# A change to a kernel

A Trainium2 kernel in Tile. Each change is traced through the code before it is run; then its result is given, and at the end why.

## The inputs

The reference program's inputs, by name, type and shape:

~~~text
x: float32 [8, 256, 512]
ctx_2048: float32 [8, 256, 512]
g_xattn: float32 [2]
g_ffn: float32 [2]
L0_xattn_w: float32 [512]
L0_xattn_u: float32 [512]
L0_ffn_W1: float32 [2048, 512]
L0_ffn_W2: float32 [512, 2048]
L0_ffn_W3: float32 [2048, 512]
L1_xattn_time_decay: float32 [512]
L1_xattn_time_first: float32 [512]
L1_ffn_gate_w: float32 [8, 512]
L1_ffn_w1: float32 [8, 1024, 512]
L1_ffn_w2: float32 [8, 512, 1024]
L1_ffn_w3: float32 [8, 1024, 512]
~~~

## The kernel

This version passes the check below. Parts that the changes do not touch are left out, as marked.

~~~python
from contextlib import ExitStack
import concourse.bass as bass
import concourse.tile as tile
from concourse import mybir
from concourse._compat import with_exitstack
from concourse.masks import make_identity
FP = mybir.dt.float32
U32 = mybir.dt.uint32
I32 = mybir.dt.int32
AF = mybir.ActivationFunctionType
ALU = mybir.AluOpType
AX = mybir.AxisListType
PSUM = bass.MemoryType.PSUM
DRAM = bass.MemoryType.DRAM
P = 128
T = 256
NS = 8
NT = NS * T
NB = T // P
D = 512
DC = D // P
TG = 512
NG = 4
H0 = 2048
HH = 1024
KC = HH // P
NE = 8
EPS = 1e-5
NEG = -1e38
JITTER2 = 0.02
MOST = 69.0
PARTS = ((0, 256), (256, 336))
CAP = 592
BLOCKS = -(-CAP // P)
EARLY = (6, 7)
ROW = D + 4
NOBODY = 60000.0
# ... lines 38 to 58 left out
):
    nc = tc.nc
    const = ctx.enter_context(tc.tile_pool(name="const", bufs=1))
    work = ctx.enter_context(tc.tile_pool(name="work", bufs=2))
    small = ctx.enter_context(tc.tile_pool(name="small", bufs=2))
    dram = ctx.enter_context(tc.tile_pool(name="dram", bufs=1, space=DRAM))
    ps_gl = ctx.enter_context(tc.tile_pool(name="ps_gl", bufs=3, space=PSUM))
    ps_o = ctx.enter_context(tc.tile_pool(name="ps_o", bufs=3, space=PSUM))
    ps_st = ctx.enter_context(tc.tile_pool(name="ps_st", bufs=2, space=PSUM))
    def v4(name, shape=(P, DC, T)):
        return work.tile(list(shape), FP, tag="v4", name=name, bufs=35)
    def u2(shape, name):
        return work.tile(shape, FP, tag="u2", name=name, bufs=16)
    def h1(width, name):
        return work.tile([P, width], FP, tag="h1", name=name, bufs=17)
    def flat(ap):
        return ap.rearrange("p a t -> p (a t)")
    def run(bg, n):
        for _ in range(n):
            for step in bg:
                if step is None:
                    break
            else:
                return
    def chain(*gens):
        for gen in gens:
            yield from gen
    def take(gen):
        for _ in gen:
            pass
# ... lines 89 to 91 left out
    LATER = 1e9
    SLACK = 0.8
    def pe(width, n=1, bank=False):
        return "P", n * max(0.28, 0.00169 * width), bank
    def dve(width, slope=1.0):
        return "V", 0.09 + 0.00105 * slope * width, False
    def act(width, slope=1.0):
        return "A", 0.2 + 0.0008 * slope * width, False
    POWER = ("G", 0.8, False)
    def pool(width):
        return "G", 0.2 + 0.0024 * width, False
    def dma(length):
        return "D", length, False
    class Line:
        def __init__(self, *gens, first=False):
            self.gen = chain(*gens)
            self.at = clock["P"]
            self.bank = None
            self.first = first
            lines.insert(sum(line.first for line in lines) if first else len(lines), self)
            self.go_on()
        def go_on(self):
            self.op = next((op for op in self.gen if op is not None), None)
            if self.op is None:
                lines.remove(self)
        def starts(self):
            return max(self.waits(), clock[self.op[0]])
        def waits(self):
            return max(self.at, min(banks) if self.op[2] else 0.0)
        def write(self):
            engine, length, bank = self.op
            end = self.starts() + length
            if bank:
                self.bank = banks.index(min(banks))
                banks[self.bank] = LATER
            elif self.bank is not None:
                banks[self.bank] = end
                self.bank = None
            clock[engine] = end
            self.at = end + 0.16
            self.go_on()
    def fill():
        while True:
            ready = [(line.starts(), i) for i, line in enumerate(lines) if line.op[0] != "P"]
            if not ready or min(ready)[0] >= clock["P"]:
                return
            lines[min(ready)[1]].write()
    def finish(line):
        while line in lines:
            if line.starts() >= LATER:
                next(other for other in lines if other.bank is not None).write()
            else:
                line.write()
    def product(length, write):
        for line in [*lines]:
            while line in lines and line.op[0] == "P" and line.waits() + SLACK <= clock["P"]:
                line.write()
        write()
        clock["P"] += length
        fill()
    queue = dram.tile([NE * NT, ROW], FP, name="queue")
# ... lines 153 to 155 left out
    def load_x(s):
        x[s] = v4(f"x{s}")
        nc.sync.dma_start(out=x[s], in_=x_in[:, :, s * T : (s + 1) * T])
    def load_ctx(l, s):
        t = v4(f"c{l}_{s}")
        nc.sync.dma_start(out=t, in_=ctx_in[:, :, s * T : (s + 1) * T])
        return t
    def load_first():
        x[0], t = v4("x0"), v4("c0_0")
        for b in range(NB):
            bs = slice(b * P, (b + 1) * P)
            nc.sync.dma_start(out=x[0][:, :, bs], in_=x_in[:, :, bs])
            nc.sync.dma_start(out=t[:, :, bs], in_=ctx_in[:, :, bs])
        return t
    def new_w13(name):
        return tuple(
            [[v4(f"{t}_{name}_{i}{j}", (P, 2, D)) for j in range(2)] for i in range(2)] for t in ("w1", "w3")
        )
    def new_w2(name):
        return [v4(f"w2_{name}_{j}", (P, 2, D)) for j in range(KC // 2)]
    def fill_w13(tiles, *srcs):
        for j in range(2):
            for t, src in zip(tiles, srcs):
                for i in range(2):
                    nc.sync.dma_start(
                        out=t[i][j],
                        in_=src[i * 2 * P : (i + 1) * 2 * P, j * D : (j + 1) * D].rearrange("(c p) h -> p c h", p=P),
                    )
        return tiles
    def fill_w2(tiles, src):
        for j, t in enumerate(tiles):
            dma = nc.sync.dma_start(
                out=t, in_=src[j * 2 * P : (j + 1) * 2 * P, :].rearrange("(k p) d -> p k d", p=P)
            )
        return dma
    def w13_of(w, c, k):
        return w[c // 2][k // 4][:, c % 2, k % 4 * P : (k % 4 + 1) * P]
    def w2_of(w, k):
        return w[k // 2][:, k % 2, :]
    def load_const(src, shape, name):
        t = const.tile(shape, FP, tag=name, name=name)
        nc.scalar.dma_start(out=t, in_=src)
        return t
    first_ctx = load_first()
    w2h = [new_w2(n) for n in "ab"]
    turned = dram.tile([H0, D], FP, name="turned")
    def by_kj(ap, i):
        return ap.rearrange("(k j i) d -> i k j d", j=8, i=16)[i]
# ... lines 204 to 213 left out
    def constant(shape, name, dt=FP):
        return const.tile(shape, dt, tag=name, name=name)
# ... lines 216 to 223 left out
    before = constant([P, P], "before")
# ... lines 225 to 241 left out
    def clear_queues():
        for e in range(NE):
            with tc.issue_after(latest_load[0].ins):
                nc.sync.dma_start(
                    out=queue[e * NT : e * NT + BLOCKS * P, :].rearrange("(b p) d -> p b d", p=P),
                    in_=empty.to_broadcast([P, BLOCKS, ROW]),
                )
            yield
# ... lines 250 to 272 left out
    def centre_gate():
        yield pe(NE, DC, True)
        ps = ps_st.tile([P, NE], FP, tag="st", name="gate_mean")
        for c in range(DC):
            nc.tensor.matmul(ps, lhsT=mean_m, rhs=gate[:, c, :], start=(c == 0), stop=(c == DC - 1))
        yield dve(DC * 80)
        for c in range(DC):
            nc.vector.tensor_tensor(gate[:, c, :], gate[:, c, :], ps, ALU.subtract)
        yield
    def layernorm(src, dst, name):
        n = src.shape[-1]
        yield dve(2 * n)
        s2 = u2([P, 2, n], f"s2_{name}")
        s1 = s2[:, 0, :]
# ... lines 287 to 291 left out
        mean = ps_st.tile([P, 1, n], FP, tag="st", name=f"mean_{name}")
# ... lines 293 to 307 left out
        var = ps_st.tile([P, n // P], FP, tag="st", name=f"var_{name}")
# ... lines 309 to 313 left out
        rs = small.tile([P, n // P], FP, tag="rs", name=f"rs_{name}", bufs=4)
# ... lines 315 to 319 left out
        rstd = ps_st.tile([P, 1, n], FP, tag="st", name=f"rstd_{name}")
# ... lines 321 to 325 left out
    def wkv(l, s, cx=None):
        if cx is None:
            cx = load_ctx(l, s)
        k = v4(f"k{l}_{s}")
        yield from layernorm(x[s], k, f"k{l}_{s}")
        for hf in range(2):
            cs = slice(2 * hf, 2 * hf + 2)
            one = (decayed_max, bounded)[l]
            yield from one(f"{l}_{s}_{hf}", 2 * hf, k[:, cs, :], cx[:, cs, :], x[s][:, cs, :])
    first_k = v4("k0_0")
    carry = {}
    def first_norm(b):
        bs = slice(b * P, (b + 1) * P)
        yield from layernorm(x[0][:, :, bs], first_k[:, :, bs], f"k0_0_{b}")
    def first_wkv(b, hf):
        bs = slice(b * P, (b + 1) * P)
        cs = slice(2 * hf, 2 * hf + 2)
        yield from decayed_max(
            f"0_0_{hf}_{b}", 2 * hf, first_k[:, cs, bs], first_ctx[:, cs, bs], x[0][:, cs, bs], carry, b < NB - 1
        )
    def attend(l, own, vv, p, den, xx):
        n = 2 * xx.shape[-1]
        num = own
        def upper():
            yield pool(n)
            nc.gpsimd.tensor_tensor(num, own, vv, ALU.mult)
            yield pool(n)
            nc.gpsimd.tensor_tensor(num, num, p, ALU.add)
        line = Line(upper(), first=True)
# ... lines 355 to 363 left out
    def decayed_max(name, c0, kk, vv, xx, carry=None, more=False):
        width = kk.shape[-1]
        old = carry.get(c0) if carry else None
        yield dve(160)
        o, a2, e2, ev, p, q = (u2([P, 2, width + 1], f"{n}_{name}") for n in ("o", "a2", "e2", "ev", "p", "q"))
        dd = u2([P, 2, width], f"dd_{name}")
        nc.vector.memset(a2[:, :, 0:1], 0.0)
        if old is None:
            nc.vector.memset(o[:, :, 0:1], NEG)
            for t in (e2, ev):
                nc.vector.memset(t[:, :, 0:1], 0.0)
        else:
            for i, t in enumerate((o, e2, ev)):
                nc.scalar.copy(t[:, :, 0:1], old[:, i, :, :])
        for j in range(2):
            yield dve(width, 2.0)
            nc.vector.tensor_tensor_scan(
                o[:, j, 1:], wcol[0][:, c0 + j : c0 + j + 1].to_broadcast([P, width]), kk[:, j, :],
                NEG if old is None else old[:, 0, j, :], ALU.add, ALU.max,
            )
        yield dve(2 * width)
        nc.vector.tensor_tensor(dd, kk, o[:, :, :width], ALU.subtract)
        yield
        for j in range(2):
# ... lines 388 to 408 left out
        if more:
            carry[c0] = small.tile([P, 3, 2, 1], FP, tag="carry", name=f"carry_{name}")
            for i, t in enumerate((o, q, p)):
                nc.scalar.copy(carry[c0][:, i, :, :], t[:, :, width:])
        yield
        den = e2[:, :, :width]
# ... lines 415 to 417 left out
    def bounded(name, c0, kk, vv, xx):
        yield dve(100)
        e1, e2, ev = (u2([P, 2, T], f"{n}_{name}") for n in ("e1", "e2", "ev"))
        p, q = (u2([P, 2, T + 1], f"{n}_{name}") for n in "pq")
        nc.vector.memset(q[:, :, 0:1], 1.0)
        nc.vector.tensor_copy(p[:, :, 0:1], vv[:, :, 0:1])
# ... lines 424 to 442 left out
    def transform(mat, i, scale):
        yield pe(D)
        w = w2_of(w2h[i // KC], i % KC)
        ps = ps_o.tile([P, D], FP, tag="o", name=f"fw_{i}")
        nc.tensor.matmul(ps, lhsT=mat, rhs=w, start=True, stop=True)
        yield act(D)
        nc.scalar.activation(w, ps, AF.Copy, scale=scale)
    def fwht_kj():
        for i in range(16):
            yield from transform(hadm, i, 1.0)
            if i % 4 == 3:
                lo = i - 3
                for m in range(lo, i + 1):
                    nc.sync.dma_start(out=by_kj(turned, m), in_=w2_of(w2h[m // KC], m % KC))
            yield
    latest_load = [None]
    def fwht_i():
        for h in range(2):
            latest_load[0] = fill_w2(w2h[h], turned[h * HH : (h + 1) * HH, :])
        return [chain(*(transform(had16, k, 0.5 / H0 ** 0.5) for k in range(j, 16, 2))) for j in range(2)]
    def dispatch(s):
        stats = small.tile([P, NB, 6], FP, tag="stats", name=f"stats_{s}")
        stat = small.tile([P, NB, 2], FP, tag="stat", name=f"stat_{s}")
        rs = small.tile([P, NB, 1], FP, tag="rs_t", name=f"rs_t_{s}")
        shift = small.tile([P, NB, 1], FP, tag="shift", name=f"shift_{s}")
        xts = []
        for b in range(NB):
            yield pe(P, DC, True)
            tp = ps_st.tile([P, D], FP, tag="st", name=f"xt_{s}_{b}")
            for c in range(DC):
                nc.tensor.transpose(tp[:, c * P : (c + 1) * P], x[s][:, c, b * P : (b + 1) * P], ident)
            yield act(D)
            xt = u2([P, D], f"xr_{s}_{b}")
            nc.scalar.copy(xt, tp)
            r0 = (s * NB + b) * P
            nc.sync.dma_start(out=out[r0 : r0 + P, :], in_=xt)
# ... lines 479 to 487 left out
        lg_ps = ps_st.tile([P, NB, NE], FP, tag="st", name=f"lg_{s}")
        for b in range(NB):
            for c in range(DC):
                nc.tensor.matmul(
                    lg_ps[:, b, :],
                    lhsT=x[s][:, c, b * P : (b + 1) * P],
# ... lines 494 to 498 left out
        def full(name):
            return small.tile([P, NB, NE], FP, tag=name, name=f"{name}_{s}")
        def col(name):
            return small.tile([P, NB, 1], FP, tag=name, name=f"{name}_{s}")
        def wide(t):
            return t.to_broadcast([P, NB, NE])
        def each(t):
            return t.rearrange("p (o e) -> p o e", o=1).to_broadcast([P, NB, NE])
# ... lines 507 to 509 left out
        meta = small.tile([P, NB, 4], FP, tag="meta", name=f"meta_{s}")
# ... lines 511 to 514 left out
        nc.vector.scalar_tensor_tensor(shift, stat[:, :, 0:1], -1.0, rs, ALU.mult, ALU.mult)
        nc.vector.tensor_copy(meta[:, :, 0], token[:, s * NB : (s + 1) * NB])
        for r in range(2):
            yield dve(5 * 100)
# ... lines 519 to 522 left out
            if r == 0:
                nc.vector.tensor_copy(meta[:, :, 1:2], sm)
            nc.vector.tensor_tensor(oh[r], each(rank), wide(sm), ALU.is_equal)
            yield dve(3 * 100)
            nc.vector.tensor_tensor(fac, ab, wide(mx), ALU.max)
            nc.vector.tensor_tensor(df, wide(mx), lg, ALU.subtract)
            nc.vector.scalar_tensor_tensor(fac, fac, JITTER2, df, ALU.mult, ALU.is_ge)
            yield act(16)
# ... lines 531 to 534 left out
            nc.vector.reciprocal(sm, sm)
            nc.vector.tensor_scalar(meta[:, :, 2 + r : 3 + r], sm, tgf_half, None, ALU.mult)
            if r == 0:
                nc.vector.scalar_tensor_tensor(lg, oh[0], -1e30, lg, ALU.mult, ALU.add)
# ... lines 539 to 543 left out
        n_ps = ps_st.tile([P, NB, NE], FP, tag="st", name=f"n_{s}")
        nc.tensor.matmul(n_ps, lhsT=before, rhs=sel, start=True, stop=False)
        nc.tensor.matmul(n_ps, lhsT=ones, rhs=taken, start=False, stop=True)
        yield dve(16)
        nc.vector.tensor_tensor(pos, n_ps, each(home), ALU.add)
# ... lines 549 to 553 left out
        for r in range(2):
            nc.vector.tensor_tensor(oh[r], oh[r], pos, ALU.mult)
            nc.vector.tensor_reduce(sm, oh[r], AX.X, ALU.add)
            pl = small.tile([P, NB], U32, tag=f"pl{r}", name=f"pl{r}_{s}")
# ... lines 558 to 560 left out
        for b in range(NB):
            yield act(D, 1.4)
            row = u2([P, ROW], f"row_{s}_{b}")
            nc.scalar.activation(row[:, :D], xts[b], AF.Identity, scale=rs[:, b, :], bias=shift[:, b, :])
            nc.gpsimd.tensor_copy(row[:, D:ROW], meta[:, b, :])
            for r in range(2):
                yield "G", 2.8, False
                nc.gpsimd.indirect_dma_start(
                    out=queue[:, :],
# ... lines 570 to 574 left out
    def hidden(xn, w1, w3, k, width, name, t=None, both=None):
        if both is not None:
            gp, lp = both[:, 0, :], both[:, 1, :]
        elif 2 * width <= 512:
            both = ps_gl.tile([P, 2, width], FP, tag="gl", name=f"gl_{name}")
            gp, lp = both[:, 0, :], both[:, 1, :]
        else:
            gp = ps_gl.tile([P, width], FP, tag="gl", name=f"gp_{name}")
            lp = ps_gl.tile([P, width], FP, tag="gl", name=f"lp_{name}")
        for ps, w in ((gp, w1), (lp, w3)):
            for c in range(DC):
                nc.tensor.matmul(ps, lhsT=w13_of(w, c, k), rhs=xn(c)[:, :width], start=(c == 0), stop=(c == DC - 1))
        if t is None:
            t = h1(width, f"t_{name}")
        nc.scalar.activation(t, gp, AF.Tanh, scale=0.5)
        nc.vector.scalar_tensor_tensor(t, t, 1.0, gp, ALU.add, ALU.mult)
        nc.vector.tensor_tensor(t, t, lp, ALU.mult)
        return t
    def unit(xn, w1, w3, k, width, name, t, both=None):
        if both is None:
            both = ps_gl.tile([P, 2, width], FP, tag="gl", name=f"gl_{name}")
        gp, lp = both[:, 0, :], both[:, 1, :]
        def write(ps, w):
            for c in range(DC):
                nc.tensor.matmul(ps, lhsT=w13_of(w, c, k), rhs=xn(c)[:, :width], start=(c == 0), stop=(c == DC - 1))
        for ps, w in ((gp, w1), (lp, w3)):
            product(pe(width, DC)[1], lambda: write(ps, w))
        def gated():
            yield act(width)
            nc.scalar.activation(t, gp, AF.Tanh, scale=0.5)
            yield dve(width)
            nc.vector.scalar_tensor_tensor(t, t, 1.0, gp, ALU.add, ALU.mult)
            yield dve(width)
            nc.vector.tensor_tensor(t, t, lp, ALU.mult)
        return gated()
    xns = {}
    def first_ffn_norm(b):
        bs = slice(b * P, (b + 1) * P)
        yield from layernorm(x[0][:, :, bs], xns[0][:, :, bs], f"f_0_{b}")
    def ffn_norm(s):
        xns[s] = v4(f"xn_{s}")
        yield from layernorm(x[s], xns[s], f"f_{s}")
    def first_ffn_hidden(rest, fw):
        hs = [h1(T, f"t_f0_{k}") for k in range(2 * KC)]
        units = []
        for b in range(NB):
            bs = slice(b * P, (b + 1) * P)
            if b:
                fw = [Line(part) for part in fw]
            for k in range(0, 2 * KC, 2):
                for line in units[-6:-4] if len(units) >= 6 else []:
                    finish(line)
                ps = ps_gl.tile([P, 4, P], FP, tag="gl", name=f"gl_f0_{k}_{b}")
                gated = [
                    unit(
                        lambda c: xns[0][:, c, bs], *w13[j // KC], j % KC, P, f"f0_{j}_{b}", hs[j][:, bs],
                        ps[:, 2 * (j % 2) : 2 * (j % 2) + 2, :],
                    )
# ... lines 633 to 635 left out
            if b < NB - 1:
                finish(rest)
        for part in fw:
            finish(part)
        return hs, units[-2 * KC :]
    def ffn_hidden(s):
        hs, units = [], []
        for k in range(2 * KC):
            if k >= 3:
                finish(units[k - 3])
            hs.append(h1(T, f"t_f{s}_{k}"))
            gated = unit(lambda c: xns[s][:, c, :], *w13[k // KC], k % KC, T, f"f{s}_{k}", hs[k])
            units.append(Line(gated, first=True))
        return hs, units
    def ffn_out(s, hs, units):
        def update(c, o):
            yield dve(T)
            nc.vector.scalar_tensor_tensor(
                x[s][:, c, :], o, tgf[:, 0:1], x[s][:, c, :], ALU.mult, ALU.add
            )
        def write(c, o, k0):
            for k in range(k0, k0 + 4):
                nc.tensor.matmul(
                    o, lhsT=w2_of(w2h[k // KC], k % KC)[:, c * P : (c + 1) * P], rhs=hs[k],
                    start=(k == 0), stop=(k == 2 * KC - 1),
                )
        updates = []
        for c in range(DC):
            if c >= 3:
                finish(updates[c - 3])
            o = ps_o.tile([P, T], FP, tag="o", name=f"o_f{s}_{c}")
            for k in range(0, 2 * KC, 4):
                for line in units[k : k + 4]:
                    finish(line)
                product(pe(T, 4)[1], lambda: write(c, o, k))
            updates.append(Line(update(c, o), first=True))
        return updates
    experts = {}
    def new_expert(name):
        return (*new_w13(name), new_w2(name))
    def fill_expert(tiles, e):
        fill_w13(tiles, w1T[e], w3T[e])
        fill_w2(tiles[2], w2T[e])
        return tiles
    def load_expert(e):
        experts[e] = fill_expert(new_expert(f"e{e}"), e)
    def unpack(e, mt, n, name):
        who = small.tile([P, n], U32, tag="who", name=f"who_{name}", bufs=9)
        nc.gpsimd.tensor_copy(who, mt[:, :, 0])
        wt, wb = (small.tile([P, n], FP, tag=t, name=f"{t}_{name}", bufs=9) for t in ("wt", "wb"))
        first = float(NE - e)
        nc.vector.scalar_tensor_tensor(wt, mt[:, :, 1], first, mt[:, :, 2], ALU.is_equal, ALU.mult)
        nc.vector.scalar_tensor_tensor(wb, mt[:, :, 1], first, mt[:, :, 3], ALU.not_equal, ALU.mult)
        nc.vector.tensor_tensor(wt, wt, wb, ALU.add)
        return who, wt
    def turn(r, dsts, name, rows=P):
        yield pe(P, DC, True)
        tp = ps_st.tile([P, DC, P], FP, tag="st", name=f"rt_{name}")
        for c in range(DC):
            nc.tensor.transpose(tp[:, c, :rows], r[:rows, c * P : (c + 1) * P], ident[:rows, :rows])
        yield act(D)
        for dst, cs in dsts:
            nc.scalar.copy(dst, tp[:, cs, :rows])
    parts, metas, halves, sums = {}, {}, {}, {}
    def prepare(e, i):
        lo, width = PARTS[i]
        name = f"{e}_{i}"
        n = -(-width // P)
        mt = small.tile([P, n, 4], FP, tag="mt", name=f"mt_{name}", bufs=9)
# ... lines 705 to 707 left out
        yield dve(300)
        metas[name] = unpack(e, mt, n, f"e{name}")
        per = DC if DC * width <= DC * T else 2
        tiles = [v4(f"q_{name}_{j}") for j in range(DC // per)]
        views = [
            t.rearrange("p c t -> p (c t)")[:, : per * width].rearrange("p (c t) -> p c t", c=per)
# ... lines 714 to 716 left out
        for b in range(n):
            rows = min(P, width - b * P)
            bs = slice(b * P, b * P + rows)
            r = u2([P, D], f"r_{name}_{b}")
            nc.sync.dma_start(out=r[:rows, :], in_=queue[r0 + b * P : r0 + b * P + rows, :D])
            yield dma(3.0)
            dsts = [(v[:, :, bs], slice(j * per, (j + 1) * per)) for j, v in enumerate(views)]
            yield from turn(r, dsts, f"{name}_{b}", rows)
            yield
        parts[name] = lambda c: views[c // per][:, c % per, :]
        halves[name] = views
    def old_rows(who, b, end, name):
        g = u2([P, D], f"g_{name}")
        nc.gpsimd.indirect_dma_start(
            out=g, out_offset=None, in_=out[:end, :],
            in_offset=bass.IndirectOffsetOnAxis(ap=who[:, b : b + 1], axis=0),
            bounds_check=end - 1, oob_is_err=False,
        )
        return g
    def new_rows(who, b, g, end):
        nc.gpsimd.indirect_dma_start(
            out=out[:end, :],
            out_offset=bass.IndirectOffsetOnAxis(ap=who[:, b : b + 1], axis=0),
            in_=g, in_offset=None, bounds_check=end - 1, oob_is_err=False,
        )
    def compute(weights, xq, wt, g, width, name, bg=iter(()), n=0, leave=None):
        w1, w3, w2 = weights
        blocks = [(b, min(P, width - b * P)) for b in range(len(g))]
        ys = [ps_o.tile([P, D], FP, tag="o", name=f"y_{name}_{b}") for b, _ in blocks]
        ts = []
        def add(k, b, rows):
            nc.tensor.matmul(
                ys[b][:rows, :], lhsT=ts[k][:, b * P : b * P + rows], rhs=w2_of(w2, k),
                start=(k == 0), stop=(k == KC - 1),
            )
        for k in range(KC):
            t = None if width <= T else u2([P, width], f"t_{name}_{k}")
            ts.append(hidden(xq, w1, w3, k, width, f"{name}_{k}", t))
            if k > 0 and leave is None:
                for block in blocks:
                    add(k - 1, *block)
            run(bg, n)
        for b, rows in blocks:
            for k in range(KC - 1 if leave is None else 0, KC):
                add(k, b, rows)
            if leave is not None:
                weigh(g[b], ys[b], wt, b, rows)
                leave(b)
        if leave is None:
            for b, rows in blocks:
                weigh(g[b], ys[b], wt, b, rows)
    HALF = PARTS[1][1] // 2
    def sum_weights(e, last=False):
        sums[e] = []
        for n, w in zip("13", experts[e]):
            (a11, a21), (a12, a22) = w
            s1, s2, s4 = (v4(f"s{i}_{n}_{e}", (P, 2, D)) for i in (1, 2, 4))
            sums[e].append((a11, a12, a22, s1, s2, a21, s4))
            nc.vector.tensor_tensor(s1, a21, a22, ALU.add)
            yield
            nc.vector.tensor_tensor(s2, s1, a11, ALU.subtract)
            yield
            nc.vector.tensor_tensor(s4, a12, s2, ALU.subtract)
            yield
        if last:
            last_sum(e)
    def last_sum(e):
        for a11, *_, s3, _ in sums[e]:
            nc.vector.tensor_tensor(s3, a11, s3, ALU.subtract)
    def sum_tokens(name):
        b1, b2 = halves[name]
        (b11, b12), (b21, b22) = ((b[:, :, :HALF], b[:, :, HALF:]) for b in (b1, b2))
        t1, t2, t3, t4 = (
            t[:, i, :, :] for t in (u2([P, 2, 2, HALF], f"ta_{name}"), u2([P, 2, 2, HALF], f"tb_{name}")) for i in range(2)
        )
        nc.vector.tensor_tensor(t1, b12, b11, ALU.subtract)
        nc.vector.tensor_tensor(t2, b22, t1, ALU.subtract)
        nc.vector.tensor_tensor(t3, b22, b12, ALU.subtract)
        nc.vector.tensor_tensor(t4, b21, t2, ALU.subtract)
        sums[name] = b11, b21, b22, t1, t2, t3, t4
        yield
    def compute_paired(e, tokens, wt, g, name, leave=None):
        w2 = experts[e][2]
        width = 2 * HALF
        blocks = [(b, min(P, width - b * P)) for b in range(len(g))]
        ys = [ps_o.tile([P, D], FP, tag="o", name=f"y_{name}_{b}") for b, _ in blocks]
        b11, b21, b22, t1, t2, t3, t4 = tokens
        ts = {}
        def add(k, b, rows):
            nc.tensor.matmul(
                ys[b][:rows, :], lhsT=ts[k][:, b * P : b * P + rows], rhs=w2_of(w2, k),
                start=(k == 0), stop=(k == KC - 1),
            )
        def product(ps, to, k, weights, toks):
            for c in range(2):
                nc.tensor.matmul(
                    ps[:, to, :], lhsT=weights[:, c, k * P : (k + 1) * P], rhs=toks[:, c, :],
                    start=(c == 0), stop=(c == 1),
                )
        def twice(t):
            return t.to_broadcast([P, 2, HALF])
        def six(k, n):
            a11, a12, a22, s1, s2, s3, s4 = sums[e][n]
            r = u2([P, 4, HALF], f"h{n}_{name}_{k}")
            ps = ps_gl.tile([P, 3, HALF], FP, tag="gl", name=f"pa{n}_{name}_{k}")
            product(ps, 0, k, a11, b11)
            product(ps, 1, k, a12, b21)
            product(ps, 2, k, s2, t2)
            nc.scalar.copy(r[:, 1, :], ps[:, 0, :])
            nc.vector.tensor_tensor(r[:, 0:4:3, :], ps[:, 1:3, :], twice(r[:, 1:2, :]), ALU.add)
            yield
            ps = ps_gl.tile([P, 3, HALF], FP, tag="gl", name=f"pb{n}_{name}_{k}")
            product(ps, 0, k, s1, t1)
            product(ps, 1, k, s3, t3)
            product(ps, 2, k, s4, b22)
            nc.vector.tensor_tensor(r[:, 1:3, :], ps[:, 0:2, :], twice(r[:, 3:4, :]), ALU.add)
            nc.vector.tensor_tensor(r[:, 3, :], ps[:, 1, :], r[:, 1, :], ALU.add)
# ... lines 834 to 836 left out
        def put(n):
            for _ in range(min(n, len(late))):
                add(*late.pop(0))
        for k in range(KC // 2):
            last = k == KC // 2 - 1
            rs = []
            for n in range(2):
                both = six(k, n)
                next(both)
                put(2 * n if not last else 0)
                rs.append(next(both))
            put(2 if not last else 0)
            ps = ps_gl.tile([P, 2, HALF], FP, tag="gl", name=f"pc_{name}_{k}")
            for n in range(2):
                product(ps, n, k, sums[e][n][2], t4)
            put(len(late))
            for n in range(2):
                nc.vector.tensor_tensor(rs[n][:, 2, :], ps[:, n, :], rs[n][:, 2, :], ALU.add)
            t = u2([P, 4, HALF], f"t_{name}_{k}")
            nc.scalar.activation(t, rs[0], AF.Tanh, scale=0.5)
            nc.vector.scalar_tensor_tensor(rs[0], t, 1.0, rs[0], ALU.add, ALU.mult)
            nc.vector.tensor_tensor(rs[1], rs[0], rs[1], ALU.mult)
            for i, j in enumerate((k, k + 4)):
                ts[j] = rs[1][:, 2 * i : 2 * i + 2, :].rearrange("p a t -> p (a t)")
            if leave is None:
                late += [(j, b, rows) for j in (k, k + 4) for b, rows in blocks]
        put(len(late))
        for b, rows in blocks:
            if leave is not None:
                for i in range(KC):
                    add(i // 2 + i % 2 * 4, b, rows)
            weigh(g[b], ys[b], wt, b, rows)
            if leave is not None:
                leave(b)
    def weigh(g, y, wt, b, rows):
        nc.vector.scalar_tensor_tensor(
            g[:rows, :], y[:rows, :], wt[:rows, b : b + 1], g[:rows, :], ALU.mult, ALU.add
        )
    def expert_part(weights, xq, meta, width, name, bg, n, needed=None, last=False):
        who, wt = meta
        blocks = range(-(-width // P))
        g = [old_rows(who, b, NT, f"{name}_{b}") for b in blocks]
        if needed is None:
            compute(weights, xq, wt, g, width, name, bg, n)
        else:
            paired = weights in sums
            if paired and weights not in EARLY:
                last_sum(weights)
            done = (lambda b: new_rows(who, b, g[b], NT)) if last else None
            with tc.If(needed > 0):
                if paired:
                    with tc.manual_schedule(engines={mybir.EngineType.PE}):
                        compute_paired(weights, sums[name], wt, g, name, done)
                else:
                    compute(experts[weights], xq, wt, g, width, name, leave=done)
        if not last:
            for b in blocks:
                new_rows(who, b, g[b], NT)
    def early_part(e, leaving):
        w1, w3, w2 = experts[e]
        end = NT - T
        name = f"{e}_0"
        who, wt = metas[name]
        blocks = range(PARTS[0][1] // P)
        g = []
        ys = [ps_o.tile([P, D], FP, tag="o", name=f"y_{name}_{b}") for b in blocks]
        ts, units = [], []
        def add(k):
            for b in blocks:
                nc.tensor.matmul(
                    ys[b], lhsT=ts[k][:, b * P : (b + 1) * P], rhs=w2_of(w2, k), start=(k == 0), stop=(k == KC - 1)
                )
        def leave(b):
            yield dve(D)
            weigh(g[b], ys[b], wt, b, P)
            new_rows(who, b, g[b], end)
        for k in range(KC):
            if k >= 3:
                finish(units[k - 3])
            ts.append(h1(T, f"t_{name}_{k}"))
            units.append(Line(unit(parts[name], w1, w3, k, T, f"{name}_{k}", ts[k]), first=True))
            if k > 0:
                finish(units[k - 1])
                product(pe(D, 2)[1], lambda: add(k - 1))
            if k == 2:
                for line in leaving:
                    finish(line)
                g += [old_rows(who, b, end, f"{name}_{b}") for b in blocks]
        finish(units[-1])
        product(pe(D, 2)[1], lambda: add(KC - 1))
        return [Line(leave(b), first=True) for b in blocks]
    gap = constant([P, NE], "gap")
    def early_gap():
        yield pe(NE, 1, True)
        n_ps = ps_st.tile([P, NE], FP, tag="st", name="n_early")
        nc.tensor.matmul(n_ps, lhsT=ones, rhs=taken[:, 0, :], start=True, stop=True)
        yield dve(4 * 100)
        nc.vector.memset(gap, 0.0)
        for e in EARLY:
            nc.vector.tensor_scalar(
                gap[:, e : e + 1], n_ps[:, e : e + 1], -1.0, float(PARTS[0][1]), ALU.mult, ALU.add
            )
        nc.vector.tensor_scalar(gap, gap, 0.0, None, ALU.max)
        yield dma(12.0)
    xns[0] = v4("xn_0")
    norm = [first_norm(b) for b in range(NB)]
    half = [[first_wkv(b, hf) for hf in range(2)] for b in range(NB)]
    norm_f = [first_ffn_norm(b) for b in range(NB)]
    fw = fwht_kj()
    with tc.manual_schedule(engines={mybir.EngineType.PE, mybir.EngineType.Activation, mybir.EngineType.DVE}):
        take(norm[0])
        for hf in (0, 1, 0):
            run(half[0][hf], 1)
        set_up()
        run(half[0][1], 1)
        for n, hf in ((4, 0), (2, 0), (2, 1), (2, 0), (2, 1)):
            run(fw, n)
            run(half[0][hf], 1)
            run(norm[1], 1)
        take(fw)
        take(half[0][1])
        for hf in (0, 1, 0, 1, 0):
            run(norm_f[0], 1)
            run(half[1][hf], 1)
    def then_dispatch(s, before):
        finish(before)
        yield from dispatch(s)
# ... lines 964 to 968 left out
    with tc.manual_schedule(engines=ordered):
        for s in range(NS):
            if s == 0:
                rest = Line(half[1][1], half[1][0], norm_f[1])
            if s + 1 < NS:
                ahead = Line(wkv(0, s + 1), ffn_norm(s + 1))
            if s == NS - 1:
                rows = [early_gap(), *(prepare(e, 0) for e in EARLY)]
            else:
                rows = []
            behind = Line(wkv(1, s - 1), then_dispatch(s - 1, behind), *rows) if s else Line(centre_gate())
            hs, units = ffn_hidden(s) if s else first_ffn_hidden(rest, fw)
            if s + 2 < NS:
                load_x(s + 2)
            if s == NS - 1:
                load_expert(EARLY[0])
            updates = ffn_out(s, hs, units)
            if s + 1 < NS:
                finish(ahead)
            for line in updates:
                finish(line)
        finish(behind)
        behind = Line(wkv(1, NS - 1), then_dispatch(NS - 1, behind))
        leaving = []
        for e in EARLY:
            if e not in experts:
                load_expert(e)
            leaving = early_part(e, leaving)
        for line in [*lines]:
            finish(line)
    def part(e, i, bg, n, needed=None, last=False):
        name = f"{e}_{i}"
        expert_part(experts[e] if needed is None else e, parts[name], metas[name], PARTS[i][1], name, bg, n, needed, last)
    n_ps = ps_st.tile([P, NE], FP, tag="st", name="n_all")
    nc.tensor.matmul(n_ps, lhsT=ones, rhs=taken[:, 0, :], start=True, stop=True)
    length = constant([P, NE], "length")
    nc.vector.tensor_tensor(length, n_ps, gap, ALU.add)
    over = constant([1, NE], "over")
    nc.vector.tensor_scalar(over, length[0:1, :], float(PARTS[1][0]), None, ALU.is_gt)
    needs = constant([1, NE], "needs", I32)
    nc.vector.tensor_copy(needs, over)
    more = constant([1, NE + 1], "more")
    more_i = constant([1, NE + 1], "more_i", I32)
    def count_overflow():
        nc.vector.memset(more, 0.0)
        for lo in range(CAP, NT, P):
            nc.vector.tensor_scalar(over, length[0:1, :], float(lo), None, ALU.is_gt)
            nc.vector.tensor_tensor(more[:, :NE], more[:, :NE], over, ALU.add)
        nc.vector.tensor_reduce(more[:, NE:], more[:, :NE], AX.X, ALU.add)
        nc.vector.tensor_copy(more_i, more)
    place = constant([P, 1], "place")
    def longer(e, n, spare):
        fill_expert(spare, e)
        nc.vector.tensor_scalar(place, token[:, 0:1], float(CAP), None, ALU.add)
        with tc.For_i(0, n, 1):
            used, row_f = (small.tile([P, 1], FP, tag=t, name=f"{t}_{e}") for t in ("used", "row_f"))
            row_i = small.tile([P, 1], U32, tag="row_i", name=f"row_i_{e}")
# ... lines 1026 to 1030 left out
            nc.vector.tensor_scalar(place, place, float(P), None, ALU.add)
            r = u2([P, ROW], f"r_l{e}")
            nc.gpsimd.indirect_dma_start(
                out=r, out_offset=None, in_=queue[:, :],
                in_offset=bass.IndirectOffsetOnAxis(ap=row_i[:, 0:1], axis=0),
            )
            mt = small.tile([P, 1, 4], FP, tag="mt", name=f"mt_l{e}", bufs=9)
# ... lines 1038 to 1040 left out
            nc.vector.tensor_scalar(mt[:, 0, 0:1], mt[:, 0, 0:1], NOBODY, None, ALU.add)
            meta = unpack(e, mt, 1, f"l{e}")
            t = v4(f"q_l{e}")
            take(turn(r, [(t[:, :, :P], slice(0, DC))], f"l{e}"))
            expert_part(spare, lambda c: t[:, c, :P], meta, P, f"l{e}", iter(()), 0)
    def overflow():
        spare = new_expert("spare")
        total = nc.values_load(more_i[0:1, NE : NE + 1], min_val=0, max_val=NE * -(-(NT - CAP) // P))
        with tc.If(total > 0):
            for e in range(NE):
                n = nc.values_load(more_i[0:1, e : e + 1], min_val=0, max_val=-(-(NT - CAP) // P))
                with tc.If(n > 0):
                    longer(e, n, spare)
    order = [*EARLY, *(e for e in range(NE) if e not in EARLY)]
    todo = [(e, i) for e in order for i in range(len(PARTS)) if i or e not in EARLY]
    busy = [mybir.EngineType.PE, mybir.EngineType.Activation, mybir.EngineType.DVE]
    ready = 0
    def prepare_on(at):
        nonlocal ready
        want = at + 1
        while want < len(todo) and todo[want][1]:
            want += 1
        while ready <= min(want, len(todo) - 1):
            ready += 1
            yield from prepare(*todo[ready - 1])
    take(prepare_on(-1))
    for at, (e, i) in enumerate(todo):
        nxt = order.index(e) + 1
        if nxt == len(EARLY) + 1 and i == 0:
            count_overflow()
            overflow()
        load_next = nxt < NE and order[nxt] not in experts
        early_load = i or e == order[len(EARLY)]
        if load_next and early_load:
            load_expert(order[nxt])
        needed = None
        if i:
            engines = busy + [mybir.EngineType.Pool] * (at == len(todo) - 1)
            needed = nc.values_load(needs[0:1, e : e + 1], engines=engines, min_val=0, max_val=1)
        bg = prepare_on(at)
        if i == 0:
            bg = chain(bg, sum_tokens(f"{e}_1"), sum_weights(e))
        elif e == EARLY[0]:
            take(chain(sum_weights(EARLY[1], True), sum_tokens(f"{EARLY[1]}_1")))
        part(e, i, bg, 2, needed, at == len(todo) - 1)
        take(bg)
        if load_next and not early_load:
            load_expert(order[nxt])
def kernel(**inputs):
    import numpy as np
    import concourse.bacc as bacc
    from concourse.bass_utils import run_bass_kernel_spmd
    a = {n: np.asarray(v) for n, v in inputs.items()}
    def cols(v):
        return v.reshape(DC, P).T
    had = np.array([[1.0]], np.float32)
    while had.shape[0] < P:
        had = np.block([[had, had], [had, -had]])
    laid = {
        "xT": a["x"].reshape(-1, D).T,
        "ctxT": a["ctx_2048"].reshape(-1, D).T,
        "g_xattn": a["g_xattn"],
        "g_ffn": a["g_ffn"],
        "w0": cols(a["L0_xattn_w"]),
        "u0": cols(a["L0_xattn_u"]),
        "W1T": a["L0_ffn_W1"].T,
        "W2T": a["L0_ffn_W2"].T,
        "W3T": a["L0_ffn_W3"].T,
        "td1": cols(a["L1_xattn_time_decay"]),
# ... lines 1110 to 1115 left out
    }
    nc = bacc.Bacc("TRN2", target_bir_lowering=False, num_devices=1)
    arrays, args = {}, []
    for name, v in laid.items():
        v = np.ascontiguousarray(v)
        arrays[f"in_{name}"] = v
        args.append(nc.dram_tensor(f"in_{name}", v.shape, mybir.dt.from_np(v.dtype), kind="ExternalInput").ap())
    args.append(nc.dram_tensor("out_0", (NG * TG, D), FP, kind="ExternalOutput").ap())
# ... lines 1124 to 1128 left out
~~~

## The check

Each version is built for the chip and then run in the instruction-level simulator with its race detector on. The run must end, and the outputs must be finite and agree with the reference within bounds. A version can fail by a data race, a semaphore race, a deadlock, NaN or inf, wrong values, a read of memory that it has not written, or a refusal by the build. The simulator fills memory that was never written with NaN and refuses most reads of bytes that still belong to an earlier tile. Tile gives a tile its slot at its first write; tiles of one tag take their slots in the order in which the code first writes them, while other ready work may be reordered; a deadlock over slots is found when the kernel is built. The race detector takes semaphore waits and drains, with what follows from them, as order. Queue order serves between TensorE's matmuls and transposes, except in the row-tile case below; on another engine it does not order a compute instruction's write after an earlier compute instruction's read, whatever the distance. It also counts as data races, when nothing orders them, two engines on one PSUM bank and 32-partition quadrant, reads included; two matmuls from different row tiles of one tiling mode into one bank and quadrant; and two Pool instructions in which different Q7 cores both read or both write the same 16 partitions, the cores being counted from each operand's start partition. A wait on an engine's compute instruction covers its earlier compute instructions. Most reads of SBUF or PSUM bytes last written under another tensor's name are refused, padding included.

## Change 1, to the kernel above

~~~diff
--- before.py
+++ after.py
@@ -739,8 +739,16 @@
             out_offset=bass.IndirectOffsetOnAxis(ap=who[:, b : b + 1], axis=0),
             in_=g, in_offset=None, bounds_check=end - 1, oob_is_err=False,
         )
-    def compute(weights, xq, wt, g, width, name, bg=iter(()), n=0, leave=None):
+    def compute(weights, xq, wt, g, width, name, bg=iter(()), n=0, leave=None, e=None):
         w1, w3, w2 = weights
+        if e is not None:
+            hs, ss = {}, {}
+            for k in range(KC // 2):
+                for j in (k, k + KC // 2):
+                    hs[j] = hidden(xq, w1, w3, j, width, f"{name}_{j}")
+                    run(bg, n)
+                ss[k] = sum_units(hs, k, name)
+            return outputs(e, hs, ss, wt, g, name)
         blocks = [(b, min(P, width - b * P)) for b in range(len(g))]
         ys = [ps_o.tile([P, D], FP, tag="o", name=f"y_{name}_{b}") for b, _ in blocks]
         ts = []
@@ -765,6 +773,72 @@
         if leave is None:
             for b, rows in blocks:
                 weigh(g[b], ys[b], wt, b, rows)
+    HC = D // 2
+    down = {}
+    def sum_down(e):
+        w2 = experts[e][2]
+        t1, t2, t3, t4 = (v4(f"t{i}_2_{e}", (P, 4, HC)) for i in (1, 2, 3, 4))
+        down[e] = t1, t2, t3, t4
+        for i in range(2):
+            ks = slice(2 * i, 2 * i + 2)
+            (b11, b12), (b21, b22) = ((w2[j][:, :, :HC], w2[j][:, :, HC:]) for j in (i, i + 2))
+            for t, a, b in ((t1, b12, b11), (t2, b22, t1[:, ks, :]), (t3, b22, b12), (t4, t2[:, ks, :], b21)):
+                nc.vector.tensor_tensor(t[:, ks, :], a, b, ALU.subtract)
+                yield
+    def sum_units(hs, k, name):
+        (a11, a21), (a12, a22) = ((hs[j][:, :P], hs[j][:, P : 2 * P]) for j in (k, k + KC // 2))
+        s1, s2, s3, s4 = (
+            t[:, i, :] for t in (h1(2 * P, f"{n}_{name}_{k}").rearrange("p (i t) -> p i t", i=2) for n in ("sa", "sb"))
+            for i in range(2)
+        )
+        nc.vector.tensor_tensor(s1, a21, a22, ALU.add)
+        nc.vector.tensor_tensor(s2, s1, a11, ALU.subtract)
+        nc.vector.tensor_tensor(s3, a11, a21, ALU.subtract)
+        nc.vector.tensor_tensor(s4, a12, s2, ALU.subtract)
+        return s1, s2, s3, s4
+    def outputs(e, hs, ss, wt, g, name, leave=None):
+        w2 = experts[e][2]
+        t1, t2, t3, t4 = down[e]
+        left, right = slice(0, HC), slice(HC, D)
+        low, high = (lambda k: k), (lambda k: k + KC // 2)
+        def unit_of(half, at):
+            return lambda k: hs[half(k)][:, at * P : (at + 1) * P]
+        def weight_of(half, cs):
+            return lambda k: w2_of(w2, half(k))[:, cs]
+        def sum_of(i):
+            return lambda k: ss[k][i - 1]
+        def product_of(ps, cs, a, b):
+            for k in range(KC // 2):
+                nc.tensor.matmul(ps[:, cs], lhsT=a(k), rhs=b(k), start=(k == 0), stop=(k == KC // 2 - 1))
+        def bank(n):
+            return ps_o.tile([P, D], FP, tag="o", name=f"y{n}_{name}")
+        u, y0, y1 = (u2([P, D], f"{n}_{name}") for n in ("u", "y0", "y1"))
+        ps = bank("a")
+        product_of(ps, left, unit_of(low, 0), weight_of(low, left))
+        product_of(ps, right, unit_of(high, 0), weight_of(high, left))
+        nc.scalar.copy(u[:, left], ps[:, left])
+        nc.vector.tensor_tensor(y0[:, left], ps[:, right], u[:, left], ALU.add)
+        ps = bank("b")
+        product_of(ps, left, sum_of(2), lambda k: t2[:, k, :])
+        product_of(ps, right, sum_of(1), lambda k: t1[:, k, :])
+        nc.vector.tensor_tensor(u[:, right], ps[:, left], u[:, left], ALU.add)
+        nc.vector.tensor_tensor(y0[:, right], ps[:, right], u[:, right], ALU.add)
+        nc.vector.tensor_tensor(y1[:, right], ps[:, right], u[:, right], ALU.add)
+        ps = bank("c")
+        product_of(ps, left, sum_of(4), weight_of(high, right))
+        product_of(ps, right, sum_of(3), lambda k: t3[:, k, :])
+        nc.vector.tensor_tensor(y0[:, right], ps[:, left], y0[:, right], ALU.add)
+        weigh(g[0], y0, wt, 0, P)
+        if leave is not None:
+            leave(0)
+        nc.vector.tensor_tensor(u[:, left], ps[:, right], u[:, right], ALU.add)
+        nc.vector.tensor_tensor(y1[:, right], ps[:, right], y1[:, right], ALU.add)
+        ps = bank("d")
+        product_of(ps, left, unit_of(high, 1), lambda k: t4[:, k, :])
+        nc.vector.tensor_tensor(y1[:, left], u[:, left], ps[:, left], ALU.subtract)
+        weigh(g[1], y1, wt, 1, P)
+        if leave is not None:
+            leave(1)
     HALF = PARTS[1][1] // 2
     def sum_weights(e, last=False):
         sums[e] = []
@@ -799,9 +873,12 @@
         w2 = experts[e][2]
         width = 2 * HALF
         blocks = [(b, min(P, width - b * P)) for b in range(len(g))]
-        ys = [ps_o.tile([P, D], FP, tag="o", name=f"y_{name}_{b}") for b, _ in blocks]
+        pairs = e in down
+        if pairs:
+            blocks = blocks[2:]
+        ys = {b: ps_o.tile([P, D], FP, tag="o", name=f"y_{name}_{b}") for b, _ in blocks}
         b11, b21, b22, t1, t2, t3, t4 = tokens
-        ts = {}
+        ts, ss = {}, {}
         def add(k, b, rows):
             nc.tensor.matmul(
                 ys[b][:rows, :], lhsT=ts[k][:, b * P : b * P + rows], rhs=w2_of(w2, k),
@@ -858,26 +935,30 @@
             nc.vector.tensor_tensor(rs[1], rs[0], rs[1], ALU.mult)
             for i, j in enumerate((k, k + 4)):
                 ts[j] = rs[1][:, 2 * i : 2 * i + 2, :].rearrange("p a t -> p (a t)")
-            if leave is None:
+            if pairs:
+                ss[k] = sum_units(ts, k, name)
+            if leave is None or pairs:
                 late += [(j, b, rows) for j in (k, k + 4) for b, rows in blocks]
         put(len(late))
         for b, rows in blocks:
-            if leave is not None:
+            if leave is not None and not pairs:
                 for i in range(KC):
                     add(i // 2 + i % 2 * 4, b, rows)
             weigh(g[b], ys[b], wt, b, rows)
             if leave is not None:
                 leave(b)
+        if pairs:
+            outputs(e, ts, ss, wt, g, name, leave)
     def weigh(g, y, wt, b, rows):
         nc.vector.scalar_tensor_tensor(
             g[:rows, :], y[:rows, :], wt[:rows, b : b + 1], g[:rows, :], ALU.mult, ALU.add
         )
-    def expert_part(weights, xq, meta, width, name, bg, n, needed=None, last=False):
+    def expert_part(weights, xq, meta, width, name, bg, n, needed=None, last=False, e=None):
         who, wt = meta
         blocks = range(-(-width // P))
         g = [old_rows(who, b, NT, f"{name}_{b}") for b in blocks]
         if needed is None:
-            compute(weights, xq, wt, g, width, name, bg, n)
+            compute(weights, xq, wt, g, width, name, bg, n, e=e)
         else:
             paired = weights in sums
             if paired and weights not in EARLY:
@@ -998,7 +1079,7 @@
             finish(line)
     def part(e, i, bg, n, needed=None, last=False):
         name = f"{e}_{i}"
-        expert_part(experts[e] if needed is None else e, parts[name], metas[name], PARTS[i][1], name, bg, n, needed, last)
+        expert_part(experts[e] if needed is None else e, parts[name], metas[name], PARTS[i][1], name, bg, n, needed, last, e if needed is None else None)
     n_ps = ps_st.tile([P, NE], FP, tag="st", name="n_all")
     nc.tensor.matmul(n_ps, lhsT=ones, rhs=taken[:, 0, :], start=True, stop=True)
     length = constant([P, NE], "length")
@@ -1079,10 +1160,10 @@
             needed = nc.values_load(needs[0:1, e : e + 1], engines=engines, min_val=0, max_val=1)
         bg = prepare_on(at)
         if i == 0:
-            bg = chain(bg, sum_tokens(f"{e}_1"), sum_weights(e))
+            bg = chain(bg, sum_tokens(f"{e}_1"), sum_weights(e), sum_down(e))
         elif e == EARLY[0]:
             take(chain(sum_weights(EARLY[1], True), sum_tokens(f"{EARLY[1]}_1")))
-        part(e, i, bg, 2, needed, at == len(todo) - 1)
+        part(e, i, bg, 3, needed, at == len(todo) - 1)
         take(bg)
         if load_next and not early_load:
             load_expert(order[nxt])
~~~

### Trace

1. The hunks, in order.
 - `compute` gains `e`. With `e` set it makes eight `hidden` tiles (tag `h1`, 256 wide), calls `sum_units` four times, then `outputs`.
 - `sum_down` makes four tiles of tag `v4` per expert, on VectorE.
 - `sum_units` makes two `h1` tiles per k.
 - `outputs` takes four `ps_o` banks in turn and three `u2` tiles.
 - `compute_paired` keeps `ys` only for block 2 when `e in down`, and calls `sum_units` and `outputs` inside the If.
 - `expert_part` and `part` pass `e` through.
 - The main loop appends `sum_down(e)` to `bg`, and `n` goes from 2 to 3.

2. Is `down[e]` set, and are all of its halves written in the trace, before `outputs` reads them? `run(bg, n)` stops at each bare `yield`. Visible bare yields for e=0, i=0: `prepare(0,1)` three (336 columns, three blocks), `prepare(1,0)` two, `sum_tokens` one, `sum_weights` six, `sum_down` eight. That is 20. Calls are 8 × 3 = 24. Lines 705-707 and 714-716 of `prepare` are left out and might hold more, but the visible count leaves four spare. The old n=2 gave 16, too few, which explains the change to 3.

3. Is the algebra right? For inner pair (low, high), A = [a11 a12; a21 a22] with rows as token blocks, taken transposed, and B by D halves.
 - s1 = a21+a22, s2 = s1-a11, s3 = a11-a21, s4 = a12-s2.
 - t1 = b12-b11, t2 = b22-t1, t3 = b22-b12, t4 = t2-b21.
 - With p1 = a11·b11, `y0[left]` = p1 + a12·b21. `u[right]` = p1+s2·t2, and `y0[right]` adds s1·t1 and s4·b22.
 - `u[left]` = p1+s2t2+s3t3, and `y1[left]` subtracts a22·t4. `y1[right]` adds s1t1 and s3t3.

 These are the Winograd forms. Values hold.

4. Are PSUM groups sharing a bank safe? In `bank("a")` the left group runs with `start` on k=0, then the right group starts. The second start clears the bits of the whole bank but not the data, and the left group is already finished. Within each bank groups run one after another on TensorE, so no partial sum is lost. VectorE takes at most one PSUM input in each: `ps[:, right]` with `u`, then `weigh` with `y0` from SBUF. Legal.

5. Do the `h1` slots suffice? In `compute`: eight `hidden` tiles plus eight sums is 16, against 17. In `compute_paired` eight sums. This closes, though (0,0) holds 16 until its `outputs` is done.

6. Do the `v4` slots suffice? There are 35. One expert's weights are 4 + 4 (w1, w3) + 4 (w2) = 12 tiles. `sum_weights` adds 3 × 2 = 6. `prepare` adds one tile for part 0 (4 × 256 ≤ 1024) and two for part 1 (4 × 336 = 1344 > 1024).
 `order` is 6, 7, 0, 1, 2, 3, 4, 5 and `todo` starts (6,1), (7,1), (0,0), (0,1), (1,0).
 - `take(prepare_on(-1))`: `want` goes 0, 1, 2, so q 6_1, q 7_1 and q 0_0 are written.
 - at=0 (6,1): `sum_weights(7, True)` adds 6. The total is 24 weights + 6 + 2 + 2 + 1 = 35, exactly the passing limit.
 - at=1 (7,1): `load_next` is true with `i` = 1, so expert 0's 12 tiles are written into slots that (6,1) frees.
 - at=2 (0,0): `nxt` = 3, `order[3]` = 1 is not loaded, and `e == order[len(EARLY)]`, so `load_expert(1)` comes before the part.

7. Walk the (0,0) trip, after experts 6 and 7 and the overflow path have released theirs. First writes in code order: w of 0 (12), q 0_0 (1, 13 held), w of 1 (12, 25), q 0_1 (2, 27), q 1_0 (1, 28), s of 0 (6, 34). The old code stopped at 34 of 35. Now `sum_down` asks for t1, t2, t3, t4: t1 takes slot 35. q 0_0 is last read by the matmuls of the eighth `hidden`, which depend on none of these tiles, so it can free one slot for t2. t3 and t4 then need two more.

8. Can anything else be freed before t3 is written? Each holder in turn:
 - Expert 0's w1 and w3 quadrants: a11, a12, a22 and a21 all sit in `sums[0]`, read by `last_sum` and `compute_paired` in (0,1).
 - Expert 0's w2: read by `outputs` in (0,0) and again in (0,1).
 - s of 0 and q 0_1: read by `compute_paired` in (0,1).
 - t1, t2: read by `outputs` in both parts, through `down[e]`.
 - Expert 1's 12 tiles: read by (1,0) and (1,1).
 - q 1_0: read by (1,0).

 The held set is 12 + 12 + 2 + 1 + 6 + 2 = 35, full.

9. Could (0,1) run ahead and release s or q 0_1? Its body is under `tc.If(needed > 0)`, scheduled as one unit, and that unit now calls `outputs(0, ...)`, which reads t3 and t4. So it waits on the very tiles that wait for its slots. It also asks for eight more `h1` tiles, while (0,0) holds 16 of 17 until its own `outputs` has read t3. Could (1,0) run ahead to release q 1_0? Its `h1` tiles come after those of (0,1) in tag order, and one freed slot would still leave t4 without one. The cycle is shut: t3 waits for a slot, every slot waits for a reader in (0,1) or later, and these wait for t3.

10. Later experts, briefly: for e=1 the next load comes after part (1,0). 12 + 2 + 1 + 6 + 4 = 25 held, and the load asks for 12, 37 in all, so its last two tiles wait for (1,1). That part needs none of them, so this later case is only a delay. The trap is specific to e=0, where `load_expert(1)` precedes the part.

11. Weighing. The arithmetic, bank use and operand rules close on the printed lines. The slot count at (0,0) does not: 37 tiles of tag `v4` must be live together against 35, and no reordering of ready work frees one. This is independent of data and is found while slots are assigned at build, before any run. The forecast is a deadlock over slots.

Verdict before the run: it deadlocks (chance of passing: 6 in 100).

### Result

The version deadlocked.

~~~text
DeadlockException: Deadlock detected!
Tile who_e4_1_10327 (needed by I-10328, InstTensorCopy from kernel.py::684) is waiting for a slot of tag 'who' of pool 'small' (bufs=9); all of that tag's slots are held by who_e0_0_5675, who_e0_1_7835, who_e1_0_7886, who_e1_1_8440, who_e2_0_8491, who_e2_1_9069, who_e3_0_9120, who_e3_1_9698, who_e4_0_9749.
Tile t3_2_0_7981 (needed by I-7998, InstTensorTensor from kernel.py::786) is waiting for a slot of tag 'v4' of pool 'work' (bufs=35); all of that tag's slots are held by q_0_1_0_7842, q_0_1_1_7843, q_1_0_0_7893, s1_1_0_7935, s1_3_0_7954, s2_1_0_7936, s2_3_0_7955, s4_1_0_7937, s4_3_0_7956, t1_2_0_7979, t2_2_0_7980, w1_e0_00_5895, w1_e0_01_5896, w1_e0_10_5897, w1_e0_11_5898, w1_e1_00_7788, w1_e1_01_7789, w1_e1_10_7790, w1_e1_11_7791, w2_e0_0_5903, w2_e0_1_5904, w2_e0_2_5905, w2_e0_3_5906, w2_e1_0_7796, w2_e1_1_7797, w2_e1_2_7798, w2_e1_3_7799, w3_e0_00_5899, w3_e0_01_5900, w3_e0_10_5901, w3_e0_1 [cut]
Tile wt_e4_1_10329 (needed by I-10331, InstTensorScalarPtr from kernel.py::687) is waiting for a slot of tag 'wt' of pool 'small' (bufs=9); all of that tag's slots are held by wt_e0_0_5677, wt_e0_1_7837, wt_e1_0_7888, wt_e1_1_8442, wt_e2_0_8493, wt_e2_1_9071, wt_e3_0_9122, wt_e3_1_9700, wt_e4_0_9751.
If the tiles on a line above must be live at the same time, raise bufs= for their tag or give some of them another tag.
  line 1205, in kernel: with tile.TileContext(nc) as tc:
~~~

## Trying a fix

Steps 7 to 9 found it: `t3_2_0` gets none of the 35 `v4` slots, twelve going to expert 1's weights; that line's list is cut. The `who` and `wt` lines, bufs 9, look like knock-on waits. Expert 1's load must follow part (0,0), as step 10's loads do.

~~~diff
--- before.py
+++ after.py
@@ -1152,5 +1152,5 @@
             overflow()
         load_next = nxt < NE and order[nxt] not in experts
-        early_load = i or e == order[len(EARLY)]
+        early_load = i
         if load_next and early_load:
             load_expert(order[nxt])
~~~

Part (0,0) now needs 12 + 1 + 2 + 1 + 6 + 4 = 26 slots of `v4`. Once `q_0_0` is free, 25 stay and the load asks for 12: its last two tiles wait for (0,1), which needs no new `v4` tile. The risk is that the scheduler must pass a waiting load at an If; the message's `who_e4_0`, placed beyond stuck Ifs, suggests that it can. Wrong values hidden behind the deadlock remain possible. Chance of passing: 72 in 100.

The patched version passed the check.

The run confirms that delaying expert 1's load clears the slots, that no other fault in the check was hidden, and that the `If` of (0,1) is scheduled while the load's last two tiles still wait; it was not run on a chip. The patch cures the fault and gives up issuing the load ahead of (0,0). "Expert 1's load must follow part (0,0)" is too strong: loading only its eight w1 and w3 tiles early makes 34, and 33 once `q_0_0` is free, though no run tested that.

## Why change 1 failed

A slot of a tag is freed only after its tile's last use, so tiles that must be live together cannot outnumber `bufs`. Before the change the early load fitted: the live set at part (0,0) peaked one slot under the limit, since no t tiles existed.

On a chip. The build stops while the instructions are being ordered, so no program exists and nothing reaches a chip.

The trace in hindsight. Steps 7 to 9 decided it, and step 8's sum of 35 recounts. Steps 5 and 9 are false on one point: (0,0) need not hold 16 `h1` tiles until `outputs` has read t3, because the four low `hidden` tiles are last read for `bank("a")`, which reads no t tile. The verdict does not rest on it, since the `If` unit of (0,1) reads t3 and t4 itself. Step 7 also lists w of 0 before q of (0,0), though `take(prepare_on(-1))` writes q of (0,0) first; the count is the same. Step 2 leaned on left-out lines of `prepare` and said so. The patched version's pass bears out that the t-tile arithmetic, the bank reuse and step 10's later case, 37 asked with only a delay, do no harm in the check.

To carry over. When a change adds tiles to a shared tag, recount the live set at each trip, above all at a trip where a prefetch is issued earlier than in the others, and ask which holder can be freed without the new tile.
